# Tanh-gated cross-attention block followed by an int-quantised gated feed-forward

A Trainium2 kernel in raw Bass, and a series of changes to it. Each change is traced through the code, then its result is given.

The kernel walks over NG groups of 512 rows, normalises `x`, projects queries, keys and values, forms attention, and adds the tanh-gated output projection to the residual before a quantised feed-forward part. The sync, Scalar, Vector, Pool and Tensor engines each run their own instruction stream, and `body(i, j, ...)` overlaps the projections of group `i` with the attention of group `j`. Scores go through the PSUM pairs `spair`, projections through the banks `pj`, and attention sums through `obank`; the last group also places scores and sums in `pj`. Explicit semaphores, counted cumulatively over the groups, order the hand-overs between engines and the reuse of buffers.

## The inputs

The reference program's inputs, by name, type and shape:

~~~text
x: float32 [32, 256, 512]
ctx_1024: float32 [32, 256, 512]
g_xattn: float32 [1]
g_ffn: float32 [1]
L0_xattn_Wq: float32 [512, 512]
L0_xattn_bq: float32 [512]
L0_xattn_Wk: float32 [512, 512]
L0_xattn_bk: float32 [512]
L0_xattn_Wv: float32 [512, 512]
L0_xattn_bv: float32 [512]
L0_xattn_Wo: float32 [512, 512]
L0_xattn_bo: float32 [512]
L0_ffn_clip_x: float32 [1]
L0_ffn_clip_down: float32 [1]
L0_ffn_w_gate: float32 [1408, 512]
L0_ffn_w_up: float32 [1408, 512]
L0_ffn_w_down: float32 [512, 1408]
~~~

## The kernel

This version passes the check below. Parts that the changes do not touch are left out, as marked.

~~~python
from contextlib import ExitStack
import concourse.bass as bass
from concourse import mybir
F32 = mybir.dt.float32
F16 = mybir.dt.float16
I32 = mybir.dt.int32
BF16 = mybir.dt.bfloat16
ALU = mybir.AluOpType
ACT = mybir.ActivationFunctionType
AX_X = mybir.AxisListType.X
RMAX = bass.bass_isa.ReduceOp.max
P = 128
WS = 16.0
QMAX = 127.0
MAGIC = 1.5 * 2.0 ** 23
EPS = 1e-5
NEWTON = 3
RSQRT_BITS = 1597463007.0
HIST = ("hi", "lo")
def gated_block_kernel(nc, x, ctx, g_xattn, g_ffn, Wq, bq, Wk, bk, Wv, bv, Wo, bo,
                       clip_x, clip_down, w_gate, w_up, w_down, out):
    B, S, D = x.shape
    I = w_gate.shape[0]
    H = 16
    DK = D // H
    G = 2 * S
    NG = B * S // G
    NT = G // P
    KC = D // P
    HPC = P // DK
    IC = I // P
    KH = S // P
    NU = H * 2 // 2
    NGR = NU // 2
    assert G == 512 and KC == 4 and NT == 4 and I % P == 0 and KH == 2
    SC = WS * WS
    STK = 6 * 16
# ... lines 38 to 40 left out
    h_dram = nc.dram_tensor("h_spill", [NG, P, IC * G], F32, kind="Internal").ap()
    qk_dram = nc.dram_tensor("qk_spill", [KC, P, 4, G], F16, kind="Internal").ap()
    wgu_dram = nc.dram_tensor("wgu_turned", [P, 2 * (w_gate.shape[0] // P), x.shape[2]], BF16, kind="Internal").ap()
    wd_dram = nc.dram_tensor("wd_turned", [P, w_gate.shape[0] // P, x.shape[2]], BF16, kind="Internal").ap()
    es = ExitStack()
    with es:
        sem_names = {}
        def sem(name):
            return es.enter_context(nc.semaphore(name))
        def alloc(stack, name, shape, dt):
            return stack.enter_context(nc.sbuf_tensor(name, shape, dt))
# ... lines 52 to 61 left out
        def col(k):
            return small[:, k:k + 1]
# ... lines 64 to 125 left out
        pbs = [es.enter_context(nc.psum_tensor(f"bank{n}", [P, 512], F32)) for n in range(4, 8)]
        spair = [es.enter_context(nc.psum_tensor(f"spair{n}", [P, 2, 512], F32)) for n in range(2)]
# ... lines 128 to 135 left out
        const_done = sem("const_done")
        stack_ready = sem("stack_ready")
        w_in = [sem(f"w_in{n}") for n in range(4)]
        ones_ready = sem("ones_ready")
        w_hi = sem("w_hi")
        w_lo = sem("w_lo")
        w_turned = sem("w_turned")
        w_copied_v = sem("w_copied_v")
        w_copied_s = sem("w_copied_s")
        x0_in = [sem(f"x0_in{t}") for t in range(NT)]
        x_in = sem("x_in")
        c_in = sem("c_in")
        x_stats = sem("x_stats")
        x_mv = sem("x_mv")
        x_rstd = sem("x_rstd")
        var_eps = [sem("x_var_eps"), sem("x1_var_eps")]
        guessed = [sem("x_rstd_guessed"), sem("x1_rstd_guessed")]
        newton = [sem("x_newton"), sem("x1_newton")]
        x_norm = sem("x_norm")
# ... lines 155 to 184 left out
        x1_ready = sem("x1_ready")
        x1_stored = sem("x1_stored")
        x1_stats = sem("x1_stats")
        x1_mv = sem("x1_mv")
        x1_rstd = sem("x1_rstd")
        x1_dev = sem("x1_dev")
        x1_max = sem("x1_max")
        x1_ends = sem("x1_ends")
        x1_far = sem("x1_far")
        exp_part = sem("exp_part")
        warm = sem("warm")
        m1_spread = sem("m1_spread")
        x0_mm = sem("x0_mm")
        bv_hi = sem("bv_hi")
        bv_lo = sem("bv_lo")
        bo_mm = sem("bo_mm")
        bo_ready = sem("bo_ready")
        fw_in = sem("fw_in")
        fw_max = sem("fw_max")
        fw_scale = sem("fw_scale")
# ... lines 205 to 248 left out
        def wait(eng, sem, value, alone=False):
            if isinstance(value, int):
                if value > 0:
                    eng.wait_ge(sem, value)
                return
            eng.wait_ge(sem, value)
            if alone:
                eng.sem_inc(waits_passed, 1)
# ... lines 257 to 266 left out
        NPAIR = IC
        NPIECE = NPAIR + KC
        def piece_cols(k):
            return (2 * k, 2 * k + 2) if k < NPAIR else (2 * IC + k - NPAIR, 2 * IC + k - NPAIR + 1)
        def piece_loads(k):
            return 32 * min(k + 1, NPAIR) + 16 * max(k + 1 - NPAIR, 0)
        def piece_turns(k):
            return 32 * min(k + 1, NPAIR) + 48 * max(k + 1 - NPAIR, 0)
        def piece_rounds(k):
            return 2 * min(k + 1, NPAIR) + max(k + 1 - NPAIR, 0)
        def piece_tile(buf, a):
            return buf[:, a * D:a * D + D]
# ... lines 279 to 282 left out
        KEPT = 6
        NS = NG - KEPT
        ORDER = [NG - 6, NG - 5, NG - 2, NG - 1, NG - 4, NG - 3]
        hq = [w[:, :, :].rearrange("p t d -> p (t d)") for w in (wgT, wuT)]
        KEPT_H = [hk[:, :], yh[:, :], hb[:, 0, :], hb[:, 1, :], hres[:, 0, :], hres[:, 1, :]]
        def h_place(n, par):
            return KEPT_H[ORDER.index(n)] if isinstance(n, int) and n >= NS else hb[:, par, :]
        RING = [KEPT_H[0]] + KEPT_H[2:]
        def h_read(m):
            return KEPT_H[m] if m < KEPT else RING[(m - KEPT) % len(RING)]
        PIECES = [(0, 2), (2, 6), (6, IC)]
        def w_bank(u):
            return spair[(u // 2) % 2][:, u % 2, :] if u < 2 * KC else obank[:, :]
        def x0_bank(t):
            return (obank, *pj)[t]
        def x0_place(t):
            return xT[:, :, :, t * P:t * P + P].rearrange("p k s q -> p s k q")
        def x0_turned(t):
            return x0_bank(t)[:, :].bitcast(F16).rearrange("p (s k q) -> p s k q", s=2, k=KC)
        def by_vector(u):
            return u < 2 * KC and u % 2 == 0
        def copied(u):
            if u < 2 * KC:
                return u // 2 + 1
            return u - KC + 1
        def chunk_side(i, g):
            return (g % KC, g // KC) if i == 0 else (g // 2, g % 2)
        def halves_of(i, c):
            return KC + c + 1 if i == 0 else i * 8 + 2 * c + 2
        LAST = NG - 1
        def chunk_batch(j, g):
            return (g % KC, g // KC) if j == LAST else (g // 2, g % 2)
        def x1_bank(j, t):
            return pj[t % 2] if j == LAST else pj[t % 3]
        def score_place(j, u):
            return 2 if j == LAST and u < 12 and u % 3 == 2 else u % 3 if j == LAST and u < 12 else u % 2
        def score_bank(j, u, a):
            k = score_place(j, u)
            return pj[a][:, :] if k == 2 else spair[k][:, a, :]
        def pv_bank(j, g):
            return pj[2] if j == LAST and g % 2 == 1 else obank
        @block.sync
        def _(sp):
            for t in range(NT):
                sp.dma_start(xbuf[:, t, :], xg[0][:, t, :]).then_inc(x0_in[t], 16)
            sp.dma_start(w_buf[0], w_nat[0]).then_inc(w_in[0], 16)
            sp.dma_start(w_buf[1], w_nat[1]).then_inc(w_in[1], 16)
            sp.dma_start(cbuf[:, :, :], cg[0]).then_inc(c_in, 16)
            for m in range(2, 4):
                sp.dma_start(w_buf[m], w_nat[m]).then_inc(w_in[m], 16)
            sp.dma_start(small[:, GX:GX + 1], g_xattn.partition_broadcast(P)).then_inc(small_in, 16)
            sp.dma_start(small[:, GF:GF + 1], g_ffn.partition_broadcast(P)).then_inc(small_in, 16)
            sp.dma_start(small[:, CX:CX + 1], clip_x.partition_broadcast(P)).then_inc(small_in, 16)
            sp.dma_start(small[:, CD:CD + 1], clip_down.partition_broadcast(P)).then_inc(small_in, 16)
            sp.dma_start(bqk[:, 0, :], bq.rearrange("(c p) -> p c", p=P), allow_slow_non_contiguous=True).then_inc(bias_in, 16)
            sp.dma_start(bqk[:, 1, :], bk.rearrange("(c p) -> p c", p=P), allow_slow_non_contiguous=True).then_inc(bias_in, 16)
            sp.dma_start(bqk[:, 2, :], bv.rearrange("(c p) -> p c", p=P), allow_slow_non_contiguous=True).then_inc(bias_in, 16)
            sp.dma_start(tgbo[:, :], bo.partition_broadcast(P)).then_inc(bias_in, 16)
            def load_x(n):
                wait(sp, x_hi, n * NT, alone=True)
                wait(sp, x_lo, n * NT, alone=True)
                sp.dma_start(xbuf[:, :, :], xg[n]).then_inc(x_in, 16)
            def load_c(n):
                wait(sp, c_hi, n * NT, alone=True)
                wait(sp, c_lo, n * NT, alone=True)
                sp.dma_start(cbuf[:, :, :], cg[n]).then_inc(c_in, 16)
            def turn_x(n):
# ... lines 350 to 366 left out
            def stack(i, j, c):
                wait(sp, spilled[c], i * 16 + 16, alone=True)
                if j is not None:
                    wait(sp, s_mm, j * NU + 4 * c + 4, alone=True)
                heads = qk_dram[c].rearrange("(a r) k t -> r k a t", a=HPC)
                for quad, pick in ((0, (0, 2)), (1, (0, 3)), (2, (1, 2))):
# ... lines 373 to 375 left out
            def mrow(i):
                wait(sp, mT_ready, i + 1, alone=True)
                sp.dma_start(stacks[96:97, 0, :, :].rearrange("o h (r q) -> o (h r) q", q=P),
                             mT[:, :]).then_inc(mrow_in, 16)
            def load_res(j):
                wait(sp, x1_stored, j * 16, alone=True)
                wait(sp, x1_dev, j * NT, alone=True)
                sp.dma_start(xres[:, :, :], xg[j]).then_inc(res_in, 16)
            def store_x1(j):
                wait(sp, x1_ready, j * NT + NT, alone=True)
                sp.dma_start(og[j], xres[:, :, :]).then_inc(x1_stored, 16)
# ... lines 387 to 426 left out
            def body(i, j, par, more, first=False):
                mrow(j)
                if first:
                    stack(0, None, 2)
                    stack(0, None, 3)
                    load_c(2)
                    load_x(2)
                    wait(sp, w_hi, 1)
                    wait(sp, w_lo, 1)
                    load_res(0)
                else:
                    store_x1(j - 1)
                    store_piece(j - 1)
                load_piece(j)
                spill(i, 0)
                spill(i, 1)
                if not first:
                    load_res(j)
                stack(i, j, 0)
                stack(i, j, 1)
                if more > 0:
                    turn_c(i + 1, 1 - par)
                if more > 1:
                    load_c(i + 2)
                spill(i, 2)
                spill(i, 3)
                if more > 0:
                    turn_x(i + 1)
                stack(i, j, 2)
                stack(i, j, 3)
                if more > 1:
                    load_x(i + 2)
                turn_piece(j)
# ... lines 460 to 478 left out
            def load_f(n, par):
                wait(sp, f_top, 2 * (n - 1), alone=True)
                sp.dma_start(x2[:, par, :, :], og[n]).then_inc(f_in[par], 16)
            def store_h(n, par):
                wait(sp, h_done, (n + 1) * IC, alone=True)
                sp.dma_start(h_dram[n], hb[:, par, :]).then_inc(h_out[par], 16)
# ... lines 485 to 502 left out
            def load_res3(m):
                sp.dma_start(r3[m % 3], og[group_of[m]]).then_inc(r_in[m % 3], 16)
            def load_h(k):
                wait(sp, ht_done, k + 2 if k > 0 else 1)
                sp.dma_start(RING[k % len(RING)], h_dram[k]).then_inc(h_in[k % len(RING)], 16)
            def store_y(m):
                wait(sp, y_ready, (m + 1) * NT)
                sp.dma_start(og[group_of[m]], y3[m % 3]).then_inc(y_out[m % 3], 16)
            def store_y_tiles(m):
                for t in range(NT):
                    wait(sp, y_ready, m * NT + t + 1)
                    sp.dma_start(og[group_of[m]][:, t, :], y3[m % 3][:, t, :]).then_inc(y_out[m % 3], 16)
# ... lines 515 to 543 left out
            def low_c(n, t):
                wait(pool, c_hi, n * NT + t + 1)
                wait(pool, cT_in, n * 128)
                pool.tensor_tensor(cl[:, t, :], cbuf[:, t, :], ch[:, t, :], ALU.subtract).then_inc(c_lo, 1)
            def low_x(n, t):
                wait(pool, x_hi, n * NT + t + 1)
                wait(pool, xT_in, n * 128)
                pool.tensor_tensor(xl[:, t, :], xbuf[:, t, :], xh[:, t, :], ALU.subtract).then_inc(x_lo, 1)
# ... lines 552 to 569 left out
            def x_rstds(n):
                root(n, 0)
# ... lines 572 to 578 left out
            def residual(j, t):
                wait(pool, res_in, j * 16 + 16)
                pool.tensor_tensor(xres[:, t, :], xres[:, t, :], tgbo[:, :], ALU.add).then_inc(res_bias, 1)
            def x1_rstds(j):
                root(j, 1)
# ... lines 584 to 599 left out
            def body(j, nxt):
                for g in range(NGR):
                    if nxt is not None:
                        if g < NT:
                            low_c(nxt, g)
                        else:
                            low_x(nxt, g - NT)
                    if g > 0:
                        o_low(j, g - 1)
                    if g == 2 and nxt is not None:
                        x_rstds(nxt)
                    if g >= NT:
                        residual(j, g - NT)
                o_low(j, NGR - 1)
                x1_rstds(j)
# ... lines 615 to 630 left out
        def _(act):
            def constants():
                act.wait_ge(small_in, 64)
                act.activation(small[:, TGX:TGX + 1], small[:, GX:GX + 1], ACT.Tanh).then_inc(tanh_done, 1)
                act.activation(small[:, TGF:TGF + 1], small[:, GF:GF + 1], ACT.Tanh).then_inc(tanh_done, 1)
                act.activation(small[:, EX:EX + 1], small[:, CX:CX + 1], ACT.Exp, scale=-1.0).then_inc(sig_exp, 1)
                act.activation(small[:, ED:ED + 1], small[:, CD:CD + 1], ACT.Exp, scale=-1.0).then_inc(sig_exp, 1)
            def high_c(n, t):
                if t == 0:
# ... lines 640 to 642 left out
            def high_x(n, t):
                wait(act, x_norm, n * NT + t + 1)
                if t == 0:
                    wait(act, xT_in, n * 128)
                act.activation(xh[:, t, :], xbuf[:, t, :], ACT.Copy).then_inc(x_hi, 1)
            def qk_high(i, g):
                c, w = chunk_side(i, g)
                wait(act, qk_mm, i * 8 + g + 1)
                wait(act, spilled[c], i * 16)
                act.activation(parts[:, c, 2 * w, :], pj[(g + 1) % 3][:, :], ACT.Identity,
                               bias=bqk[:, w, c:c + 1]).then_inc(qk_hi, 1)
            def v_copy(i, t):
                wait(act, v_mm, i * NT + t + 1)
                act.activation(v[:, t, :], pj[(2 + t) % 3][:, :], ACT.Copy, scale=1.0 / WS).then_inc(v_ready, 1)
            def exps(j, u):
                wait(act, s_mm, j * NU + u + 1)
                wait(act, pv_mm, j * NGR + u // 2 - 1 + 2)
                k = score_place(j, u)
                if k == 2:
                    for a in range(2):
                        act.activation(pr[:, u % 4, a, :, :].rearrange("p b q -> p (b q)"), pj[a][:, :], ACT.Exp,
                                       scale=1.0 / (SC * float(DK) ** 0.5)).then_inc((exp_part, exp_done)[a], 1)
                    return
                act.activation(pr[:, u % 4, :, :, :].rearrange("p a b q -> p (a b q)"),
                               spair[k][:, :, :].rearrange("p a q -> p (a q)"), ACT.Exp,
                               scale=1.0 / (SC * float(DK) ** 0.5)).then_inc(exp_done, 1)
            def o_high(j, g):
                c, b = chunk_batch(j, g)
                wait(act, norm_done, j * NGR + g + 1)
                wait(act, v_mm, j * NT + NT)
                act.activation(oh[:, c, b * S:b * S + S], o32[:, g % 4, :], ACT.Copy).then_inc(o_hi, 1)
            def mT_copy(i):
                wait(act, mT_mm, i + 1)
                wait(act, mrow_in, i * 16)
                act.activation(mT[:, :], obank[0:H * 2 * KH, 0:P], ACT.Copy, scale=-1.0 / SC).then_inc(mT_ready, 1)
            def w_high(m):
                act.wait_ge(w_in[m], 16)
                wait(act, w_turned, 4 * m - 4)
                act.activation(w_hb[m % 2], w_buf[m], ACT.Copy, scale=WS).then_inc(w_hi, 1)
            def w_copy(u):
                wait(act, w_turned, u + 1)
                act.activation(wT[u // KC][:, u % KC, :, :].rearrange("p a e -> p (a e)"), w_bank(u).bitcast(F16),
                               ACT.Copy).then_inc(w_copied_s, 1)
            def x0_copy(t):
                wait(act, x0_mm, t + 1)
                act.activation(x0_place(t), x0_turned(t), ACT.Copy).then_inc(xT_in, 32)
# ... lines 689 to 728 left out
            def body(i, j, nxt):
                mT_copy(j)
                if i is not None:
                    qk_high(i, 0)
                exps(j, 0)
                exps(j, 1)
                if i is not None:
                    qk_high(i, 1)
                for g in range(NGR - 1):
                    exps(j, 2 * g + 2)
                    exps(j, 2 * g + 3)
                    if i is not None and g + 2 < 8:
                        qk_high(i, g + 2)
                    if g > 0:
                        o_high(j, g - 1)
                    if nxt is not None:
                        if g < NT:
                            high_c(nxt, g)
                        else:
                            high_x(nxt, g - NT)
                    if i is not None and g in (4, 5):
                        piece_round(j, g - 4)
                o_high(j, NGR - 2)
                if i is not None:
                    v_copy(i, 0)
                if nxt is not None:
                    high_x(nxt, NT - 1)
                o_high(j, NGR - 1)
                if i is not None:
                    for t in range(1, NT):
                        v_copy(i, t)
# ... lines 760 to 778 left out
            def x_round(n, r, par, t):
                x_spread(n, r, par, t)
                x_scale(n, par, t)
# ... lines 782 to 816 left out
        def _(dve):
# ... lines 818 to 820 left out
            def constants():
                dve.wait_ge(tanh_done, 2)
                dve.wait_ge(bias_in, 64)
                dve.tensor_scalar(small[:, TGX256:TGX256 + 1], small[:, TGX:TGX + 1], 1.0 / SC, None,
                                  ALU.mult).then_inc(const_done, 1)
                dve.tensor_scalar(tgbo[:, :], tgbo[:, :], small[:, TGX:TGX + 1], None, ALU.mult).then_inc(const_done, 1)
                dve.tensor_scalar(bqk[:, 0:2, :], bqk[:, 0:2, :], WS, None, ALU.mult).then_inc(const_done, 1)
                dve.tensor_scalar(small[:, TGX16:TGX16 + 1], small[:, TGX:TGX + 1], 1.0 / WS, None, ALU.mult).then_inc(const_done, 1)
                dve.wait_ge(sig_exp, 2)
# ... lines 830 to 842 left out
                                w_bank(u).bitcast(F16)).then_inc(w_copied_v, 1)
            def guess(n, which):
                src, moments = ((mv, x_mv), (mv2, x1_mv))[which]
                wait(dve, moments, n * NT + NT)
                dve.tensor_scalar(ve[:, which, :], src[:, :, 1], EPS, None, ALU.add).then_inc(var_eps[which], 1)
                wait(dve, var_eps[which], n + 1)
                dve.tensor_scalar(rt[:, which, :].bitcast(I32), ve[:, which, :].bitcast(I32), -0.5, RSQRT_BITS,
                                  ALU.mult, ALU.add).then_inc(guessed[which], 1)
            def x_tile_stats(n, t):
                if n == 0:
                    wait(dve, x0_in[t], 16)
                else:
                    wait(dve, x_in, n * 16)
                dve.bn_stats(bst[:, t, :], xbuf[:, t, :]).then_inc(x_stats, 1)
            def x_moments(n):
                for t in range(NT):
                    wait(dve, x_stats, n * NT + t + 1, alone=True)
                    dve.bn_aggr(mv[:, t, :], bst[:, t, :]).then_inc(x_mv, 1)
                guess(n, 0)
            def x_prep_stats(n):
                for t in range(NT):
                    x_tile_stats(n, t)
# ... lines 865 to 871 left out
            def x_prep_norm(n):
                for t in range(NT):
                    x_norm_tile(n, t)
# ... lines 875 to 879 left out
            def norm(j, g):
                wait(dve, pv_mm, j * NGR + g + 1 + 2)
                if g >= 4:
                    wait(dve, o_hi, j * NGR + g - 3)
                    wait(dve, o_lo, j * NGR + g - 3)
                bank = pv_bank(j, g)
                dve.transpose(sT[:, :], bank[:, S:2 * S]).then_inc(sums_turned, 1)
                wait(dve, sums_turned, j * NGR + g + 1)
                dve.reciprocal(rT[:, :], sT[:, 0:S:32]).then_inc(recip_done, 1)
                wait(dve, recip_done, j * NGR + g + 1)
                dve.transpose(rs[:, g % 2, :].rearrange("p (b e) -> p b e", e=32),
                              rT[:, :].unsqueeze(2).to_broadcast([P, S // 32, 32])).then_inc(recip_spread, 1)
                wait(dve, recip_spread, j * NGR + g + 1)
                dve.tensor_tensor(o32[:, g % 4, :], bank[:, 0:S], rs[:, g % 2, :], ALU.mult).then_inc(norm_done, 1)
            def key_max(i, u):
                c, b, half = u // 4, (u // 2) % 2, u % 2
                h = HPC * c + 2 * half
                wait(dve, max_mm, i * NU + u + 1)
                dve.tensor_reduce(mx[:, h:h + 2, b, :], spair[u % 2][:, :, :].rearrange("p a (q k) -> p a q k", q=KH),
                                  AX_X, ALU.max).then_inc(max_done, 1)
            def value_bias():
                for c in range(KC):
                    dve.tensor_scalar(bvr[:, 0, c, :], ones32[:, :], bqk[:, 2, c:c + 1], None, ALU.mult).then_inc(bv_hi, 1)
                for c in range(KC):
                    wait(dve, bv_hi, c + 1)
# ... lines 905 to 910 left out
            def x1_tile(j, t):
                wait(dve, o_mm, j * NT + t + 1)
                wait(dve, res_bias, j * NT + t + 1)
                dve.scalar_tensor_tensor(out=xres[:, t, :], in0=x1_bank(j, t)[:, :],
                                         scalar=small[:, TGX256:TGX256 + 1], in1=xres[:, t, :],
                                         op0=ALU.mult, op1=ALU.add).then_inc(x1_ready, 1)
            def x1_tile_stats(j, t):
                wait(dve, x1_ready, j * NT + t + 1)
                dve.bn_stats(bst2[:, t, :], xres[:, t, :]).then_inc(x1_stats, 1)
            def x1_measure(j):
# ... lines 921 to 925 left out
                wait(dve, x1_rstd, j + 1)
                wait(dve, x1_mv, j * NT + NT)
                at = bass.ds(j * NT, NT)
                dve.scalar_tensor_tensor(out=shift2[:, at], in0=mv2[:, :, 0], scalar=-1.0, in1=r2[:, :],
                                         op0=ALU.mult, op1=ALU.mult)
                dve.tensor_copy(rstd2[:, at], r2[:, :])
            def x1_spread(j, t):
                dve.tensor_scalar(ndev[:, t, :], xres[:, t, :], mv2[:, t, 0:1], r2[:, t:t + 1],
                                  ALU.subtract, ALU.mult).then_inc(x1_dev, 1)
            def x1_top(j):
                at = bass.ds(j * NT, NT)
                wait(dve, x1_dev, j * NT + NT)
                dve.tensor_reduce(amax2[:, at], ndev[:, :, :], AX_X, ALU.max,
                                  apply_absolute_value=True).then_inc(x1_max, 1)
            def x1_tile_ends(t):
                wait(dve, x1_ready, LAST * NT + t + 1)
                dve.tensor_reduce(xends[:, 0, t:t + 1], xres[:, t, :], AX_X, ALU.max).then_inc(x1_ends, 1)
                dve.tensor_reduce(xends[:, 1, t:t + 1], xres[:, t, :], AX_X, ALU.min).then_inc(x1_ends, 1)
            def x1_far_ends():
                wait(dve, x1_ends, 2 * NT)
                wait(dve, x1_mv, LAST * NT + NT)
                dve.tensor_tensor(xends[:, 0, :], xends[:, 0, :], mv2[:, :, 0], ALU.subtract).then_inc(x1_far, 1)
                dve.tensor_tensor(xends[:, 1, :], mv2[:, :, 0], xends[:, 1, :], ALU.subtract).then_inc(x1_far, 1)
                wait(dve, x1_far, 2)
                dve.tensor_tensor(xends[:, 0, :], xends[:, 0, :], xends[:, 1, :], ALU.max).then_inc(x1_far, 1)
            def x1_top_last():
                wait(dve, x1_far, 3)
                wait(dve, x1_rstd, LAST + 1)
                dve.tensor_tensor(amax2[:, LAST * NT:NG * NT], xends[:, 0, :], r2[:, :], ALU.mult).then_inc(x1_max, 1)
            def piece_max(k):
                a, b = piece_cols(k)
                wait(dve, fw_in, piece_loads(k))
                src = wf[:, 0:2 * D].rearrange("p (t d) -> p t d", d=D) if k < NPAIR else wf[:, :]
                dve.tensor_reduce(wsc[:, a:b], src, AX_X, ALU.max, apply_absolute_value=True).then_inc(fw_max, 1)
            def piece_scale(k):
                a, b = piece_cols(k)
# ... lines 962 to 965 left out
            def piece_int(k):
                n = 2 * D if k < NPAIR else I
                wait(dve, fw_round, piece_rounds(k))
                wait(dve, fw_turned, piece_turns(k - 1) if k > 0 else 0)
                dve.tensor_scalar(wi[:, 0:n], wf[:, 0:n], MAGIC, QMAX, ALU.subtract, ALU.min).then_inc(fw_top, 1)
                wait(dve, fw_top, k + 1)
                dve.tensor_scalar(wi[:, 0:n], wi[:, 0:n], -QMAX - 1.0, None, ALU.max).then_inc(fw_int, 1)
            x_prep_stats(0)
            def x0_copy(t):
                wait(dve, x0_mm, t + 1)
                dve.tensor_copy(x0_place(t), x0_turned(t)).then_inc(xT_in, 32)
# ... lines 977 to 1008 left out
            def body(i, j, before, nxt):
# ... lines 1010 to 1014 left out
                for g in range(NGR - 1):
# ... lines 1016 to 1021 left out
                            x_tile_stats(nxt, 2 * g + 1)
                        if g == 1:
                            x_moments(nxt)
                        if g >= 3:
                            x_norm_tile(nxt, g - 3)
                    if before is not None:
                        if g < 2:
                            x1_spread(before, 2 * g)
                            x1_spread(before, 2 * g + 1)
                        if g == 4:
                            x1_top(before)
                    if i is not None:
                        if g == 3:
                            piece_max(j)
                            piece_scale(j)
                        if g == (6 if j < NPAIR else 5):
                            piece_int(j)
                    else:
                        if g == 3:
                            wait(dve, fw_scale, NPIECE)
# ... lines 1042 to 1073 left out
                    for t in range(2, NT):
                        x1_tile_ends(t)
                    x1_far_ends()
            body(1, 0, None, 2)
            for i in range(2, NG):
                body(i, i - 1, i - 2, i + 1 if i + 1 < NG else None)
            body(None, NG - 1, NG - 2, None)
            x1_top_last()
            dve.wait_ge(x1_max, NG)
            dve.tensor_reduce(small[:, M1:M1 + 1], amax2[:, :], AX_X, ALU.max).then_inc(m1_part, 1)
            dve.wait_ge(m1_part, 1)
            dve.wait_ge(diag_mm, 1)
            dve.tensor_scalar(diag[:, 0, :], id32[:, :], small[:, M1:M1 + 1], None, ALU.mult).then_inc(m1_part, 1)
            x1_shifts(NG - 1)
            dve.wait_ge(m1_spread, 1)
            dve.tensor_reduce(small[:, M1A:M1A + 1], pj[2][:, 0:P], AX_X, ALU.max).then_inc(m1_all, 1)
            dve.wait_ge(const_done, 8)
            dve.wait_ge(m1_all, 1)
            dve.tensor_scalar(small[:, SX:SX + 1], small[:, M1A:M1A + 1], small[:, SIGX:SIGX + 1], 1.0 / QMAX,
# ... lines 1093 to 1098 left out
            def first_ints():
                for t in range(NT):
                    wait(dve, f_round, t + 1)
                    if t < NT - 1:
                        dve.tensor_scalar(xq[:, t, :], x2[:, 0, t, :], MAGIC, QMAX, ALU.subtract,
                                          ALU.min).then_inc(f_tile_top, 1)
                        wait(dve, f_tile_top, t + 1)
                        dve.tensor_scalar(xq[:, t, :], xq[:, t, :], -QMAX - 1.0, None, ALU.max).then_inc(f_tile_int, 1)
                    else:
                        dve.tensor_scalar(xq[:, t, :], x2[:, 0, t, :], MAGIC, QMAX, ALU.subtract,
                                          ALU.min).then_inc(f_top, 2)
                        wait(dve, f_top, 2)
                        dve.tensor_scalar(xq[:, t, :], xq[:, t, :], -QMAX - 1.0, None, ALU.max).then_inc(f_int, 1)
                wait(dve, f_turned, 2)
                dve.tensor_copy(xqT[:, 0, 2:4, :].rearrange("p a e -> p (a e)"), pj[1][:, :].bitcast(BF16)).then_inc(f_ready, 1)
            def f_limit(n, par, half, first=False):
                if half == 0:
                    if first:
                        wait(dve, f_turned, 2)
                    else:
                        wait(dve, f_dma, (n - 1) * 64)
                wait(dve, f_round, n * NT + 2 * half + 2)
                part = slice(2 * half, 2 * half + 2)
                dve.tensor_scalar(xq[:, part, :], x2[:, par, part, :], MAGIC, QMAX, ALU.subtract,
                                  ALU.min).then_inc(f_top, 1)
            def f_floor(n, half):
                wait(dve, f_top, n * 2 + half + 1)
                part = slice(2 * half, 2 * half + 2)
                dve.tensor_scalar(xq[:, part, :], xq[:, part, :], -QMAX - 1.0, None, ALU.max).then_inc(f_int, 1)
# ... lines 1128 to 1196 left out
        def _(pe):
# ... lines 1198 to 1226 left out
            def three(dst, pairs, first=0, end=KC):
# ... lines 1228 to 1233 left out
                return last
            def qk(i, g, par, before=None, part=None):
                c, w = chunk_side(i, g)
                src = (xT, cT[:, par, :, :, :])[w]
                if c == 0 and w == 0:
                    wait(pe, xT_in, i * 128 + 128)
                if c == 0 and w == 1:
                    wait(pe, cT_in, i * 128 + 128)
                if i == 0 and c == 0:
                    wait(pe, w_copied_v, copied(KC * w + KC - 2))
                    wait(pe, w_copied_s, copied(KC * w + KC - 1))
                if g >= 3:
                    wait(pe, qk_lo, i * 8 + g - 2)
                elif before is not None:
                    wait(pe, x1_ready, before * NT + 2 + g)
                elif i > 0:
                    wait(pe, v_ready, i * NT)
                pairs = [([wT[w][:, k, s, c * P:c * P + P] for s in range(2)], [src[:, k, s, :] for s in range(2)])
                         for k in range(KC)]
                dst = pj[(g + 1) % 3][:, :]
                if part == 0:
                    three(dst, pairs, 0, KC // 2)
                elif part == 1:
                    three(dst, pairs, KC // 2, KC).then_inc(qk_mm, 1)
                else:
                    three(dst, pairs).then_inc(qk_mm, 1)
            def vproj(i, t, par):
                if t < 3:
                    wait(pe, qk_lo, i * 8 + (8, 6, 7)[t])
                else:
                    wait(pe, v_ready, i * NT + 1)
                three(pj[(2 + t) % 3][:, :],
                      [([cT[:, par, k, s, t * P:t * P + P] for s in range(2)], [wT[2][:, k, s, :] for s in range(2)])
                       for k in range(KC)]).then_inc(v_mm, 1)
            def oproj(j, t, i):
                if j == LAST:
                    wait(pe, exp_done, j * NU + 12)
                if j == LAST and t < 2:
                    wait(pe, o_hi, j * NGR + KC)
                    wait(pe, o_lo, j * NGR + KC)
                else:
                    wait(pe, o_hi, j * NGR + NGR)
                    wait(pe, o_lo, j * NGR + NGR)
                if j == LAST:
                    wait(pe, x1_ready, j * NT + t - 1 if t >= 2 else j * NT)
                elif t < 3:
                    wait(pe, v_ready, i * NT + 2 + t)
                else:
                    wait(pe, x1_ready, j * NT + 1)
                three(x1_bank(j, t)[:, :],
                      [([w_[:, k, t * P:t * P + P] for w_ in (oh, ol)], [wT[3][:, k, s, :] for s in range(2)])
                       for k in range(KC)]).then_inc(o_mm, 1)
            def max_pair(i, m):
                c, b = m // 2, m % 2
                if b == 0:
                    wait(pe, qk_hi, halves_of(i, c))
                if m > 0:
                    wait(pe, max_done, i * NU + 2 * m)
                else:
                    wait(pe, exp_done, i * NU)
                for qh in range(KH):
                    for a in range(HPC):
                        rows = slice(DK * a, DK * a + DK)
                        last = pe.matmul(spair[a // 2][:, a % 2, qh * S:qh * S + S],
                                         parts[rows, c, 0, b * S + qh * P:b * S + qh * P + P],
                                         parts[rows, c, 2, b * S:b * S + S], start=True, stop=True)
                        if qh == KH - 1 and a % 2 == 1:
                            last.then_inc(max_mm, 1)
            def turn_max(i):
                wait(pe, max_done, i * NU + NU, alone=True)
                wait(pe, norm_done, i * NGR, alone=True)
                pe.transpose(obank[0:H * 2 * KH, 0:P], mx[:, :, :, :].rearrange("p h b q -> p (h b q)"),
                             id32[:, :]).then_inc(mT_mm, 1)
            def score(j, u):
                (c, b), half = chunk_batch(j, u // 2), u % 2
                if u == 0:
                    wait(pe, mrow_in, j * 16 + 16)
                if b == 0 and half == 0:
                    wait(pe, stacked[c], (j + 1) * STK)
                if j == LAST and u == 2:
                    wait(pe, x1_ready, LAST * NT)
                elif j == LAST and 3 <= u < 14:
                    wait(pe, exp_done, j * NU + u - 2)
                    wait(pe, exp_part, (u - 2 + 3 - 2) // 3)
                elif u >= 2:
                    wait(pe, exp_done, j * NU + u - 1)
                else:
                    wait(pe, max_done, j * NU + 15 + u)
                for a in range(2):
                    h = HPC * c + 2 * half + a
                    for kh in range(KH):
                        last = pe.matmul(score_bank(j, u, a)[:, kh * S:kh * S + S],
                                         kst[:, h, b * S + kh * P:b * S + kh * P + P],
                                         qst[:, h, b * S:b * S + S], start=True, stop=True)
                last.then_inc(s_mm, 1)
            def pv(j, g):
                c, b = chunk_batch(j, g)
                bank = pv_bank(j, g)
                wait(pe, exp_done, j * NU + 2 * g + 2, alone=True)
                if j == LAST:
                    wait(pe, exp_part, min((2 * g + 2) // 3, 4))
                if g == 0:
                    wait(pe, v_ready, j * NT + NT, alone=True)
                    wait(pe, mT_ready, j + 1, alone=True)
                elif j < LAST:
                    wait(pe, norm_done, j * NGR + g, alone=True)
                elif g == 1:
                    wait(pe, x1_ready, j * NT)
                else:
                    wait(pe, norm_done, j * NGR + g - 1)
                for ones in (False, True):
                    for kh in range(KH):
                        for a in range(HPC):
                            h = HPC * c + a
                            at = S if ones else 0
                            last = pe.matmul(bank[DK * a:DK * a + DK, at:at + S],
                                             onesP[:, :] if ones else v[:, 2 * b + kh, DK * h:DK * h + DK],
                                             pr[:, (2 * g + a // 2) % 4, a % 2, kh, :],
                                             start=(kh == 0), stop=(kh == KH - 1))
                last.then_inc(pv_mm, 1)
            qk(0, 0, 0)
            for u in range(KC, 2 * KC):
# ... lines 1356 to 1380 left out
            def body(i, j, par, before):
                if j == 0:
                    turn_max(0)
                if i is not None:
                    qk(i, 0, par, before)
                if j > 0:
                    turn_max(j)
                if i is not None:
                    qk(i, 1, par, before)
                score(j, 0)
                score(j, 1)
                if i is not None:
                    qk(i, 2, par, before, part=0)
                if j == LAST:
                    score(j, 2)
                    for g in range(NGR - 1):
                        score(j, 2 * g + 3)
                        pv(j, g)
                        if 2 * g + 4 < NU:
                            score(j, 2 * g + 4)
                        if g == NGR - 2:
                            oproj(j, 0, None)
                for g in range(NGR - 1) if j < LAST else ():
                    score(j, 2 * g + 2)
                    pv(j, g)
                    score(j, 2 * g + 3)
                    if i is not None and g + 2 < 8:
                        qk(i, g + 2, par, before, part=1 if g == 0 else None)
                if i is not None:
                    vproj(i, 0, par)
                    max_pair(i, 0)
                pv(j, NGR - 1)
                if i is not None:
                    for t in range(1, NT):
                        vproj(i, t, par)
                        max_pair(i, t)
                for t in range(NT) if i is not None else range(1, NT):
                    oproj(j, t, i)
                    if i is not None:
                        max_pair(i, NT + t)
# ... lines 1421 to 1425 left out
            for c in range(KC):
                last = pe.matmul(obank[:, c * P:c * P + P], ones32[:, :], diag[:, c, :], start=True, stop=True)
            last.then_inc(diag_mm, 1)
            pe.wait_ge(x1_ready, NG * NT)
            pe.wait_ge(m1_part, 2)
            pe.matmul(pj[2][:, 0:P], ones32[:, :], diag[:, 0, :], start=True, stop=True).then_inc(m1_spread, 1)
            def first_turn():
                for t in range(NT):
# ... lines 1434 to 1437 left out
                    for s in range(2):
# ... lines 1439 to 1442 left out
                        if t == NT - 1:
                            last.then_inc(f_turned, 1)
            def gate_up(n, par, t, first):
                k = par * IC + t
# ... lines 1447 to 1459 left out
            def group(n, par, first=False):
                for t in range(IC):
                    gate_up(n, par, t, first)
# ... lines 1463 to 1492 left out
_INS = ['x', 'ctx_1024', 'g_xattn', 'g_ffn', 'L0_xattn_Wq', 'L0_xattn_bq', 'L0_xattn_Wk', 'L0_xattn_bk',
        'L0_xattn_Wv', 'L0_xattn_bv', 'L0_xattn_Wo', 'L0_xattn_bo', 'L0_ffn_clip_x', 'L0_ffn_clip_down',
        'L0_ffn_w_gate', 'L0_ffn_w_up', 'L0_ffn_w_down']
def kernel(**inputs):
# ... lines 1497 to 1502 left out
    for name in _INS:
        a = _np.ascontiguousarray(inputs[name])
        arrays[f"in_{name}_dram"] = a
        args.append(nc.dram_tensor(f"in_{name}_dram", a.shape, _mybir.dt.from_np(a.dtype), kind="ExternalInput").ap())
    shape = _np.shape(inputs['x'])
    out = nc.dram_tensor("out_0_dram", shape, _mybir.dt.float32, kind="ExternalOutput").ap()
# ... lines 1509 to 1512 left out
~~~

## The check

Each version is built for the chip and then run in the instruction-level simulator with its race detector on. The run must end, and the outputs must be finite and agree with the reference within bounds. A version can fail by a data race (a PSUM bank conflict among them), a semaphore race, a deadlock, NaN or inf, wrong values, a read of memory that it has not written, or a refusal by the build. The simulator fills memory that was never written with NaN and refuses most reads of bytes that still belong to an earlier tile.

## Change 1, to the kernel above

~~~diff
--- before.py
+++ after.py
@@ -142,7 +142,6 @@
         w_turned = sem("w_turned")
         w_copied_v = sem("w_copied_v")
         w_copied_s = sem("w_copied_s")
-        x0_in = [sem(f"x0_in{t}") for t in range(NT)]
         x_in = sem("x_in")
         c_in = sem("c_in")
         x_stats = sem("x_stats")
@@ -324,7 +323,7 @@
         @block.sync
         def _(sp):
             for t in range(NT):
-                sp.dma_start(xbuf[:, t, :], xg[0][:, t, :]).then_inc(x0_in[t], 16)
+                sp.dma_start(xbuf[:, t, :], xg[0][:, t, :]).then_inc(x_in, 16)
             sp.dma_start(w_buf[0], w_nat[0]).then_inc(w_in[0], 16)
             sp.dma_start(w_buf[1], w_nat[1]).then_inc(w_in[1], 16)
             sp.dma_start(cbuf[:, :, :], cg[0]).then_inc(c_in, 16)
@@ -849,10 +848,7 @@
                 dve.tensor_scalar(rt[:, which, :].bitcast(I32), ve[:, which, :].bitcast(I32), -0.5, RSQRT_BITS,
                                   ALU.mult, ALU.add).then_inc(guessed[which], 1)
             def x_tile_stats(n, t):
-                if n == 0:
-                    wait(dve, x0_in[t], 16)
-                else:
-                    wait(dve, x_in, n * 16)
+                wait(dve, x_in, n * 16 + 64 if n > 0 else t * 16 + 16)
                 dve.bn_stats(bst[:, t, :], xbuf[:, t, :]).then_inc(x_stats, 1)
             def x_moments(n):
                 for t in range(NT):
~~~

The four loads of the first group's tiles into `xbuf` now all increment `x_in` instead of one `x0_in` semaphore each, and `x_tile_stats` waits on `x_in` with new thresholds. Two things are to be checked: whether `x_in` at `t * 16 + 16` means that tile `t` of `xbuf` has landed, and whether `n * 16 + 64` matches the count reached when group `n` has landed.

The four loads `sp.dma_start(xbuf[:, t, :], xg[0][:, t, :]).then_inc(x_in, 16)` are issued one after another with no wait between them, so all four can be in flight together. `x_tile_stats(0, t)` waits for `t * 16 + 16` and then `dve.bn_stats` reads `xbuf[:, t, :]`.

The DMA page of the Trainium skill says that a transfer's engines finish independently, each adding its own 1, and that completion is not FIFO per issuing engine. A count of 16 can therefore be tile 1's whole transfer, or 12 from tile 0 and 4 from tile 1. The waits at 16, 32 and 48 name no particular tile; only 64 means that all four have landed. The first wait already fails: `bn_stats` on tile 0 may read bytes that are still missing, on a chip as well.

The later threshold holds. `load_x(n)` adds 16 per group on top of 64, and each one waits for `x_hi` at `n * NT`, so group `n` stands at `n * 16 + 64`. The wait of `x_tile_stats(0, 0)` on `x_in` is ambiguous.

Verdict: it fails with a semaphore race.

Result: the version failed with a semaphore race.

~~~text
SemaphoreRace: DVE (I-6618) waits for semaphore $118 x_in >= 16, which can be met by SP (I-52) (incremented it to 16) and also by SP (I-55) (incremented it to 64): on hardware the wait may pass after either.
~~~

## Change 2, to the kernel above

~~~diff
--- before.py
+++ after.py
@@ -142,7 +142,6 @@
         w_turned = sem("w_turned")
         w_copied_v = sem("w_copied_v")
         w_copied_s = sem("w_copied_s")
-        x0_in = [sem(f"x0_in{t}") for t in range(NT)]
         x_in = sem("x_in")
         c_in = sem("c_in")
         x_stats = sem("x_stats")
@@ -192,6 +191,7 @@
         x1_ends = sem("x1_ends")
         x1_far = sem("x1_far")
         exp_part = sem("exp_part")
+        x1_top_half = sem("x1_top_half")
         warm = sem("warm")
         m1_spread = sem("m1_spread")
         x0_mm = sem("x0_mm")
@@ -323,21 +323,16 @@
             return pj[2] if j == LAST and g % 2 == 1 else obank
         @block.sync
         def _(sp):
-            for t in range(NT):
-                sp.dma_start(xbuf[:, t, :], xg[0][:, t, :]).then_inc(x0_in[t], 16)
+            sp.dma_start(xbuf[:, :, :], xg[0]).then_inc(x_in, 16)
+            sp.dma_start(small[:, GX:GX + 1], g_xattn.partition_broadcast(P)).then_inc(small_in, 16)
+            sp.dma_start(small[:, GF:GF + 1], g_ffn.partition_broadcast(P)).then_inc(small_in, 16)
+            sp.dma_start(small[:, CX:CX + 1], clip_x.partition_broadcast(P)).then_inc(small_in, 16)
+            sp.dma_start(small[:, CD:CD + 1], clip_down.partition_broadcast(P)).then_inc(small_in, 16)
             sp.dma_start(w_buf[0], w_nat[0]).then_inc(w_in[0], 16)
             sp.dma_start(w_buf[1], w_nat[1]).then_inc(w_in[1], 16)
             sp.dma_start(cbuf[:, :, :], cg[0]).then_inc(c_in, 16)
             for m in range(2, 4):
                 sp.dma_start(w_buf[m], w_nat[m]).then_inc(w_in[m], 16)
-            sp.dma_start(small[:, GX:GX + 1], g_xattn.partition_broadcast(P)).then_inc(small_in, 16)
-            sp.dma_start(small[:, GF:GF + 1], g_ffn.partition_broadcast(P)).then_inc(small_in, 16)
-            sp.dma_start(small[:, CX:CX + 1], clip_x.partition_broadcast(P)).then_inc(small_in, 16)
-            sp.dma_start(small[:, CD:CD + 1], clip_down.partition_broadcast(P)).then_inc(small_in, 16)
-            sp.dma_start(bqk[:, 0, :], bq.rearrange("(c p) -> p c", p=P), allow_slow_non_contiguous=True).then_inc(bias_in, 16)
-            sp.dma_start(bqk[:, 1, :], bk.rearrange("(c p) -> p c", p=P), allow_slow_non_contiguous=True).then_inc(bias_in, 16)
-            sp.dma_start(bqk[:, 2, :], bv.rearrange("(c p) -> p c", p=P), allow_slow_non_contiguous=True).then_inc(bias_in, 16)
-            sp.dma_start(tgbo[:, :], bo.partition_broadcast(P)).then_inc(bias_in, 16)
             def load_x(n):
                 wait(sp, x_hi, n * NT, alone=True)
                 wait(sp, x_lo, n * NT, alone=True)
@@ -675,6 +670,10 @@
                 wait(act, mT_mm, i + 1)
                 wait(act, mrow_in, i * 16)
                 act.activation(mT[:, :], obank[0:H * 2 * KH, 0:P], ACT.Copy, scale=-1.0 / SC).then_inc(mT_ready, 1)
+            act.dma_start(bqk[:, 0, :], bq.rearrange("(c p) -> p c", p=P), allow_slow_non_contiguous=True).then_inc(bias_in, 16)
+            act.dma_start(bqk[:, 1, :], bk.rearrange("(c p) -> p c", p=P), allow_slow_non_contiguous=True).then_inc(bias_in, 16)
+            act.dma_start(bqk[:, 2, :], bv.rearrange("(c p) -> p c", p=P), allow_slow_non_contiguous=True).then_inc(bias_in, 16)
+            act.dma_start(tgbo[:, :], bo.partition_broadcast(P)).then_inc(bias_in, 16)
             def w_high(m):
                 act.wait_ge(w_in[m], 16)
                 wait(act, w_turned, 4 * m - 4)
@@ -849,10 +848,7 @@
                 dve.tensor_scalar(rt[:, which, :].bitcast(I32), ve[:, which, :].bitcast(I32), -0.5, RSQRT_BITS,
                                   ALU.mult, ALU.add).then_inc(guessed[which], 1)
             def x_tile_stats(n, t):
-                if n == 0:
-                    wait(dve, x0_in[t], 16)
-                else:
-                    wait(dve, x_in, n * 16)
+                wait(dve, x_in, n * 16 + 16)
                 dve.bn_stats(bst[:, t, :], xbuf[:, t, :]).then_inc(x_stats, 1)
             def x_moments(n):
                 for t in range(NT):
@@ -932,11 +928,12 @@
             def x1_spread(j, t):
                 dve.tensor_scalar(ndev[:, t, :], xres[:, t, :], mv2[:, t, 0:1], r2[:, t:t + 1],
                                   ALU.subtract, ALU.mult).then_inc(x1_dev, 1)
-            def x1_top(j):
-                at = bass.ds(j * NT, NT)
-                wait(dve, x1_dev, j * NT + NT)
-                dve.tensor_reduce(amax2[:, at], ndev[:, :, :], AX_X, ALU.max,
-                                  apply_absolute_value=True).then_inc(x1_max, 1)
+            def x1_top(j, half):
+                at = bass.ds(j * NT + 2 * half, 2)
+                wait(dve, x1_dev, j * NT + 2 * half + 2)
+                op = dve.tensor_reduce(amax2[:, at], ndev[:, 2 * half:2 * half + 2, :], AX_X, ALU.max,
+                                       apply_absolute_value=True)
+                op.then_inc(x1_top_half if half == 0 else x1_max, 1)
             def x1_tile_ends(t):
                 wait(dve, x1_ready, LAST * NT + t + 1)
                 dve.tensor_reduce(xends[:, 0, t:t + 1], xres[:, t, :], AX_X, ALU.max).then_inc(x1_ends, 1)
@@ -1028,8 +1025,8 @@
                         if g < 2:
                             x1_spread(before, 2 * g)
                             x1_spread(before, 2 * g + 1)
-                        if g == 4:
-                            x1_top(before)
+                        if g in (1, 3):
+                            x1_top(before, g // 2)
                     if i is not None:
                         if g == 3:
                             piece_max(j)
@@ -1080,6 +1077,7 @@
             body(None, NG - 1, NG - 2, None)
             x1_top_last()
             dve.wait_ge(x1_max, NG)
+            dve.wait_ge(x1_top_half, NG - 1)
             dve.tensor_reduce(small[:, M1:M1 + 1], amax2[:, :], AX_X, ALU.max).then_inc(m1_part, 1)
             dve.wait_ge(m1_part, 1)
             dve.wait_ge(diag_mm, 1)
@@ -1330,8 +1328,6 @@
                 c, b = chunk_batch(j, g)
                 bank = pv_bank(j, g)
                 wait(pe, exp_done, j * NU + 2 * g + 2, alone=True)
-                if j == LAST:
-                    wait(pe, exp_part, min((2 * g + 2) // 3, 4))
                 if g == 0:
                     wait(pe, v_ready, j * NT + NT, alone=True)
                     wait(pe, mT_ready, j + 1, alone=True)
~~~

The first `x` load becomes one transfer on `x_in`, the bias loads move to the Scalar queue, `x1_top` works in halves, and `pv` no longer waits on `exp_part`. Two things are to be checked: whether the `exp_done` wait in `pv` covers both halves of `pr` that it reads, and whether `x1_max` and `x1_top_half` cover all of `amax2`.

For `u` of 2, 5, 8 and 11 in the last group `exps` runs two activations: half 0 of the `pr` slot counts on `exp_part`, half 1 on `exp_done`. Any other `u` has one activation for both halves, counting on `exp_done`. Each `u` thus adds exactly 1 to `exp_done`. `pv(j, g)` reads the slots of `u` = 2g and 2g + 1 and waits for `j * NU + 2 * g + 2`, which is both. The Trainium skill's PSUM page calls the ScalarE queue strict FIFO, so half 0, queued in front of half 1, is covered too.

`x1_top` runs for `before` 0 to NG - 2, two columns per half, once `x1_dev` shows the half's two tiles. `x1_top_half` reaches NG - 1; `x1_max` reaches NG - 1, and `x1_top_last` adds the NG-th with the last four columns. The reduce waits for both totals.

Group 0 now brings `x_in` to 16 and each `load_x(n)` adds 16, matching `n * 16 + 16`. Four bias loads make the awaited 64.

Verdict: it passes the check.

Result: the version passed the check.

## Change 3, on top of change 2

~~~diff
--- before.py
+++ after.py
@@ -1320,7 +1320,7 @@
                 for a in range(2):
                     h = HPC * c + 2 * half + a
                     for kh in range(KH):
-                        last = pe.matmul(score_bank(j, u, a)[:, kh * S:kh * S + S],
+                        last = pe.matmul(spair[u % 2][:, a, kh * S:kh * S + S],
                                          kst[:, h, b * S + kh * P:b * S + kh * P + P],
                                          qst[:, h, b * S:b * S + S], start=True, stop=True)
                 last.then_inc(s_mm, 1)
@@ -1328,6 +1328,8 @@
                 c, b = chunk_batch(j, g)
                 bank = pv_bank(j, g)
                 wait(pe, exp_done, j * NU + 2 * g + 2, alone=True)
+                if j == LAST:
+                    wait(pe, exp_part, min((2 * g + 2) // 3, 4))
                 if g == 0:
                     wait(pe, v_ready, j * NT + NT, alone=True)
                     wait(pe, mT_ready, j + 1, alone=True)
~~~

`score` now always writes `spair[u % 2]` rather than the bank that `score_bank` names, and `pv` again waits on `exp_part` in the last group. Two things are to be checked: whether `exps` reads, for each `u`, the bank that `score` wrote, and whether the waits in `score` show that the earlier scores in `spair[u % 2]` have been read.

`exps` still chooses its source by `score_place`. In the last group that is `spair[0]` for `u` = 0, `spair[1]` for 1, `pj[0]` and `pj[1]` for 2, and `spair[0]` again for 3. `score` writes `spair[0]`, `spair[1]`, `spair[0]`, `spair[1]`. Reader and writer agree for `u` 0 and 1 and part at 2, where `exps` would take old contents of `pj` as scores. The restored `exp_part` wait in `pv` changes none of this.

The waits of `score` are still those of three places. `score(LAST, 2)` takes the branch `wait(pe, x1_ready, LAST * NT)`, which shows that the Vector engine has finished with `pj`. It awaits no `exp_done` of the last group, yet its matmuls now go to `spair[0]`, where `score(LAST, 0)` has left the scores that `exps(LAST, 0)` has to read.

Nothing orders that Scalar read against the Tensor write, so the scores of `u` = 0 can be overwritten under their reader. This conflict comes before the wrong source, because `exps(LAST, 0)` stands ahead of `exps(LAST, 2)` in the Scalar stream.

Verdict: it fails with a data race.

Result: the version failed with a data race.

~~~text
PsumBankConflict: PSUM bank conflict (core 0): Activation READ(spair0) and the earlier PE WRITE(spair0) both use PSUM bank 4, partitions 0-31, and nothing orders them: the earlier instruction is PE instruction #7126 and engine Activation is only synchronized with PE instructions through #7120. Two engines may not access one 2048-byte PSUM bank within the same 32-partition quadrant at the same time, reads included and whether or not their bytes overlap (here partitions 0-127 on PE and 0-127 on Activation): the bank is one single-ported RAM per partition and the hardware does not arbitrate. On trn2 the NEFF runs to completion and NRT reports TRAINIUM_NC_ERROR_TYPE_PSUM_COLLISION (NRT_EXEC_COMPLETED_WITH_ERR, code 1004), a colliding read can return corrupted data and a colliding Activation or DVE write is mostly dropped; measured for every pairing of a PE write, an Activation read or write and a DVE read or write in one block, clean across quadrants and across banks. Order the two with a semaphore wait, or put them on different banks. (neuron-cc's scheduler fences such pairs, in a pass concourse does not run; Tile serializes the accesses to each PSUM bank.)
[cut]
~~~
